# A change to a kernel

A Trainium2 kernel in raw Bass. Each change is traced through the code before it is run; then its result is given, and at the end why.

## The inputs

From the reference program:

~~~python
kernel_name = 'mk_gnn_preln_d4_gnn_r32_fa12d4'
~~~

The reference program's inputs, by name, type and shape:

~~~text
x: float32 [3125, 128]
src: int32 [100000]
dst: int32 [100000]
edge_attr_64: float32 [100000, 64]
edge_type_4: int32 [100000]
edge_weight: float32 [100000]
edge_weight1: float32 [100000, 1]
node_vec1: float32 [3125, 1]
L1_gnn_W: float32 [128, 128]
L1_gnn_att_src: float32 [8, 16]
L1_gnn_att_dst: float32 [8, 16]
L1_gnn_bias: float32 [128]
L2_gnn_W1: float32 [4, 128, 128]
L2_gnn_b1: float32 [128]
L2_gnn_W2: float32 [4, 128, 128]
L2_gnn_b2: float32 [128]
L2_gnn_W3: float32 [4, 128, 128]
L2_gnn_b3: float32 [128]
L3_gnn_Wq: float32 [128, 128]
L3_gnn_bq: float32 [128]
L3_gnn_Wk: float32 [128, 128]
L3_gnn_bk: float32 [128]
L3_gnn_Wv: float32 [128, 128]
L3_gnn_bv: float32 [128]
L3_gnn_We: float32 [64, 8]
L3_gnn_be: float32 [8]
L3_gnn_Wc1: float32 [1, 32]
L3_gnn_bc1: float32 [32]
L3_gnn_Wc2: float32 [32, 8]
L3_gnn_bc2: float32 [8]
L3_gnn_Wd1: float32 [1, 16]
L3_gnn_bd1: float32 [16]
L3_gnn_Wd2: float32 [16, 8]
L3_gnn_bd2: float32 [8]
L3_gnn_Wo: float32 [128, 128]
L3_gnn_bo: float32 [128]
L3_gnn_gamma: float32 [128]
L3_gnn_beta: float32 [128]
~~~

## The kernel

This version passes the check below. Parts that the changes do not touch are left out, as marked.

~~~python
import concourse.bass as bass
from concourse import mybir
from contextlib import ExitStack
F32 = mybir.dt.float32
I32 = mybir.dt.int32
BF16 = mybir.dt.bfloat16
ALU = mybir.AluOpType
ACT = mybir.ActivationFunctionType
AXX = mybir.AxisListType.X
P = 128
N = 3125
D = 128
W = -(-N // P)
NP = W * P
E = 100000
SB = 8
EC = -(-E // (P * 16)) * 16
TE = -(-E // P)
TILE_COLS = -(-TE // P) * P
# ... lines 20 to 22 left out
HEADS = 8
C = D // HEADS
# ... lines 25 to 28 left out
PSUM_BANK = 512
# ... lines 30 to 32 left out
T = TG * CH
SLOTS = T * P
L = TG * P
RS = 4
TYPES = 4
CAPS = (7, 3, 2, 2, 2, 2, 1, 1, 1, 1, 1, 1)
KD = len(CAPS)
S = sum(CAPS)
HT = -(-W * S // CH) * CH
TT = HT + T
BLOCK = TYPES * P
SHARES = 16
# ... lines 45 to 47 left out
THETA = (0.5, 0.3, 0.2, 0.1)
class Chain:
    def __init__(self, engine, sem):
        self.engine, self.sem, self.n = engine, sem, 0
    def __call__(self, instruction):
        instruction.then_inc(self.sem, 1)
        self.n += 1
        self.engine.wait_ge(self.sem, self.n)
class Core:
    def __init__(self, nc):
        self.nc, self.held, self.spent = nc, [], []
    def sb(self, ctx, name, shape, dt=F32):
        return ctx.enter_context(self.nc.sbuf_tensor(name, shape, dt))
    def sem(self, name):
        handle = self.nc.alloc_semaphore(name=name)
        self.held[-1].append(handle)
        return handle
# ... lines 65 to 74 left out
                def _(pool):
                    for handle in k.spent:
                        pool.sem_clear(handle)
# ... lines 78 to 81 left out
def in_one_block(k, *stages):
    with k.nc.Block() as block:
        engines = {"sync": block.sync, "gpsimd": block.gpsimd, "vector": block.vector,
                   "scalar": block.scalar, "tensor": block.tensor}
        for name in engines:
            bodies = [stage[name] for stage in stages if name in stage]
            if bodies:
                @engines[name]
                def _(engine):
                    for body in bodies:
                        body(engine)
def bc(ap, shape):
    return ap.to_broadcast(shape)
# ... lines 95 to 99 left out
def setup(k, io):
# ... lines 101 to 103 left out
    with nc.Block() as block:
        @block.sync
        def _(sp):
            full = N // P
            sp.wait_ge(s_v, 1)
            sp.dma_start(k.x[:, 0:full, :], rows_in(io["x"][0:full * P, :])).then_inc(s_load, 16)
            sp.dma_start(k.x[0:N - full * P, full, :], io["x"][full * P:N, :]).then_inc(s_load, 16)
            sp.wait_ge(s_load, 32)
        @block.gpsimd
        def _(pool):
            pool.iota(k.iota[:, :], [[1, P]], base=0, channel_multiplier=0,
                      allow_small_or_imprecise_dtypes=True).then_inc(s_io, 1)
            pool.iota(k.pid[:, :], [[1, 1]], base=0, channel_multiplier=1,
                      allow_small_or_imprecise_dtypes=True).then_inc(s_io, 1)
        @block.vector
        def _(v):
# ... lines 120 to 122 left out
            v.wait_ge(s_io, 2)
            v.tensor_scalar(k.ident[:, :], k.iota[:, :], k.pid[:, 0:1], None, ALU.is_equal).then_inc(s_id, 1)
            v.tensor_scalar(k.before[:, :], k.iota[:, :], k.pid[:, 0:1], None, ALU.is_gt).then_inc(s_id, 1)
            v.wait_ge(s_id, 2)
            v.tensor_copy(k.ident16[:, :], k.ident[:, :]).then_inc(s_id, 1)
# ... lines 128 to 134 stand in the diff
        stat = k.sb(ctx, f"{tag}_stat", [P, W, 6])
        root = k.sb(ctx, f"{tag}_root", [P, 2, W])
        s_v, s_var, s_std, s_ld = (k.sem(f"{tag}_{name}") for name in ("v", "var", "std", "loaded"))
        of = lambda n: stat[:, :, n]
        with nc.Block() as block:
            @block.vector
            def _(v):
                step = Chain(v, s_v)
                for w in range(W):
                    v.bn_stats(stat[:, w, :], src[:, w, :]).then_inc(s_v, 1)
# ... lines 145 to 153 left out
                step(v.reciprocal(root[:, 0, :], root[:, 1, :]))
                for w in range(W):
                    v.tensor_scalar(dst[:, w, :], src[:, w, :], stat[:, w, MEAN:MEAN + 1], root[:, 0, w:w + 1],
                                    ALU.subtract, ALU.mult).then_inc(s_v, 1)
                step.n += W
# ... lines 159 to 170 stand in the diff
                act.activation(root[:, 1, :], root[:, 0, :], ACT.Sqrt, bias=k.eps[:, 0:1],
                               scale=1.0 / D).then_inc(s_std, 1)
def load_by_edge(sp, tile, src, sem):
    full, some = 112, P - 1
    sp.dma_start(tile[0:full, :], src[0:full * EC].rearrange("(p e) -> p e", e=EC)).then_inc(sem, 16)
    sp.dma_start(tile[full:some, :], src[full * EC:some * EC].rearrange("(p e) -> p e", e=EC)).then_inc(sem, 16)
    sp.dma_start(tile[some:P, 0:E - some * EC], src[some * EC:E].rearrange("(p e) -> p e", p=1)).then_inc(sem, 16)
LOADS_BY_EDGE = 3
def load_tiles(sp, rows, src, sem):
    whole, more = TE // P * P, TE - 1
    sp.dma_start(rows[:, 0:TE // P, :], src[0:whole * P].rearrange("(c q e) -> q c e", q=P, e=P)).then_inc(sem, 16)
# ... lines 182 to 186 left out
def places(k, tag, ctx, key, buckets, pos, idle, whole_tiles, start=None, bank=0, ready=None, first=None, spread=None,
# ... lines 188 to 196 left out
    tiles = k.sb(ctx, f"{tag}_tiles", [P, buckets], I32)
# ... lines 198 to 205 left out
        step = Chain(v, s_v)
# ... lines 207 to 257 left out
    def tensor(pe):
        pe.wait_ge(s_count, buckets + 1)
        pe.matmul(k.ps[bank][:, 0:buckets], k.ones[:, :], count[:, :], start=True, stop=True)
        pe.matmul(k.ps[bank + 1][:, 0:buckets], k.before[:, :], count[:, :], start=True, stop=True)\
            .then_inc(s_sum, 1)
# ... lines 263 to 265 left out
    within, at = room[:, 0:EC], room[:, EC:2 * EC]
# ... lines 267 to 322 left out
    def tensor(pe):
        pe.wait_ge(s_diag, 1)
        pe.matmul(k.ps[6][:, 0:P], k.ones[:, :], diag[:, :], start=True, stop=True).then_inc(s_row, 1)
        pe.wait_ge(s_tail, W + 1)
        pe.wait_ge(s_link, 1)
        pe.matmul(k.ps[7][:, 0:W], diag[:, :], tail[:, :], start=True, stop=True).then_inc(s_base, 1)
    return {"ranks": ranks, "spread": spread, "tensor": tensor}
def send_edges(pool, s_out, rec, pos, table, base=0):
# ... lines 331 to 346 left out
    node, wgt, rows, rows1 = edges
# ... lines 348 to 350 left out
        dst = k.sb(ctx, "flag_dst", [P, EC])
        back = k.sb(ctx, "flag_back", [P, EC])
        steps_back = k.sb(ctx, "steps_back", [P, 1])
        s_z, s_dst, s_ld, s_cv, s_back, s_n = (k.sem("edge_pads_set"), k.sem("dst_loaded"), k.sem("edges_loaded"),
                                               k.sem("flag_v"), k.sem("steps_back_counted"),
                                               k.sem("steps_back_summed"))
        pads = slice(E - (P - 1) * EC, EC)
        last = P - 1
# ... lines 359 to 376 left out
        def tensor(pe):
            pe.wait_ge(s_back, 1)
            pe.matmul(k.ps[6][:, 0:1], k.ones[:, :], steps_back[:, 0:1], start=True, stop=True).then_inc(s_n, 1)
# ... lines 380 to 391 left out
            load_tiles(sp, rows[:, 1, :, :], io["dst"], s_ld)
            load_tiles(sp, rows[:, 0, :, :], io["src"], s_ld)
# ... lines 394 to 398 left out
    node, wgt, rows, rows1 = edges
# ... lines 400 to 403 left out
    sorted_i = [nc.dram_tensor(f"sorted_{name}", [P * EC], I32).ap() for name in ("src", "dst", "type")]
    sorted_f = [nc.dram_tensor(f"sorted_{name}", [P * EC], F32).ap() for name in ("weight", "weight1")]
    with ExitStack() as ctx:
        rec = k.sb(ctx, "sort_rec", [P, EC, F])
        dist = k.sb(ctx, "sort_dist", [P, EC])
# ... lines 409 to 411 left out
        tmp = k.sb(ctx, "sort_tmp", [P, EC], I32)
# ... lines 413 to 417 left out
        s_own, s_v, s_pos, s_list, s_back, s_kept, s_st, s_fin, s_z, s_w1 = (
            k.sem(f"sort_{name}") for name in ("own_made", "v", "places_made", "listed", "read_back", "kept",
                                               "stored", "reloaded", "dist_cleared", "dist_loaded"))
# ... lines 421 to 459 left out
        def tensor(pe):
            half["tensor"](pe)
            whole["tensor"](pe)
# ... lines 463 to 509 left out
    per = 2 * PAIRS * CHUNKS
# ... lines 511 to 516 left out
    s_z, s_w = k.sem("attr_cleared"), k.sem("attr_weights_loaded")
    s_at = [k.sem(f"attr_loaded{q}") for q in range(2)]
    s_tr, s_cp, s_mm, s_ev = (k.sem(f"attr_{name}") for name in ("transposed", "copied", "terms_done", "terms_kept"))
    s_st = [k.sem(f"attr_terms_stored{q}") for q in range(2)]
# ... lines 521 to 526 left out
    C7 = TILE_COLS // P
# ... lines 528 to 560 left out
    def tensor(pe, first, last):
        if first == 0:
            pe.wait_ge(s_w, 48)
            transposes(pe, 0)
        for c in range(first, last):
            if c + 1 < chunks:
                transposes(pe, c + 1)
            products(pe, c)
# ... lines 569 to 652 left out
        sp.nop(nofuse=True)
# ... lines 654 to 662 left out
    node, wgt, rows, rows1 = edges
# ... lines 664 to 666 left out
        tmp = k.sb(ctx, "src_tmp", [P, EC], I32)
# ... lines 668 to 691 left out
        s_hot, s_used, s_sum, s_row, s_back, s_crow, s_out = (
            k.sem(f"count_{name}") for name in ("hot", "used", "window_summed", "row_copied", "turned", "turn_kept",
                                                "stored"))
        s_sent = k.pool_dma_sems("src_sent")
        banks = [(b, b * PSUM_BANK, min(PSUM_BANK, NP - b * PSUM_BANK)) for b in range(-(-NP // PSUM_BANK))]
        B = len(banks)
        per = PSUM_BANK // P
        C7 = TILE_COLS // P
# ... lines 700 to 869 left out
        def sync(sp):
            attr["sync"](sp)
            sp.sem_inc(s_out, 16)
            with sp.Fori(0, W - KD) as b:
                sp.wait_ge(s_crow, (b + 2) * B)
                sp.nop(nofuse=True)
                sp.dma_start(k.counts[:, :, bass.ds(b * P + KD * P, P)].rearrange("w p d -> p w d"), crow[:, :, :])\
                    .then_inc(s_out, 16)
            sp.wait_ge(s_out, 16 * (W - KD) + 16)
# ... lines 879 to 886 left out
    def sync(sp):
        sp.wait_ge(s_p, 2)
        view = table.rearrange("(c p e) r -> c p e r", c=CH, e=TT // CH)
        for c in range(CH):
            sp.dma_start(view[c], pad[:, :, :]).then_inc(s_out, 16)
        sp.wait_ge(s_out, 16 * CH)
    return {"gpsimd": gpsimd, "sync": sync}
def dist_terms(k, io, ctx, dist):
    H1 = 16
    wd1 = k.sb(ctx, "wd1_all", [P, H1])
    bd1 = k.sb(ctx, "bd1_all", [P, H1])
    wd2 = k.sb(ctx, "wd2_all", [P, H1 * HEADS])
# ... lines 899 to 937 stand in the diff
    return ap.rearrange("p (g c) -> p g c", c=CH)
def visits(k, ctx, tiles):
    win = k.sb(ctx, "visit_window", [P, T])
    win_src = k.win_src
# ... lines 942 to 954 left out
    def vector(v):
        step = Chain(v, s_v)
# ... lines 957 to 962 left out
        for b in range(1, W):
            mask = past[:, b % 2, :]
# ... lines 965 to 987 left out
        loc = node[:, 0, :]
# ... lines 989 to 1004 left out
    tmp = k.sb(ctx, "last_tmp", [P, 3, W])
# ... lines 1006 to 1008 left out
        step = Chain(v, s_v)
# ... lines 1010 to 1030 left out
    def tensor(pe):
        pe.matmul(k.ps[7][:, 0:W], k.before[:, :], k.deg[:, :], start=True, stop=True)
        pe.matmul(k.ps[7][:, P:P + W], k.ones[:, :], k.deg[:, :], start=True, stop=True).then_inc(s_pe, 1)
    return {"vector": vector, "tensor": tensor}
def conservation(k, io, ctx):
    HC = 32
# ... lines 1037 to 1039 left out
    nv = k.sb(ctx, "cons_node_vec", [P, W, 1])
    hid = k.sb(ctx, "cons_hidden", [P, HC, W])
    s_z, s_ld, s_v, s_lin, s_sig = (k.sem("cons_cleared"), k.sem("cons_loaded"), k.sem("cons_v"),
# ... lines 1043 to 1045 left out
    loads = [(wc1[:, 0, :], flat("L3_gnn_Wc1")), (wc1[:, 1, :], io["L3_gnn_bc1"].partition_broadcast(P)),
             (wc2[:, :, :].rearrange("p a b -> p (a b)"), flat("L3_gnn_Wc2")),
             (bc2[:, :], io["L3_gnn_bc2"].partition_broadcast(P)),
             (nv[:, 0:full, :], rows_in(io["node_vec1"][0:full * P, :])),
             (nv[0:N - full * P, full, :], io["node_vec1"][full * P:N, :])]
    def sync(sp):
        sp.wait_ge(s_z, 1)
# ... lines 1053 to 1060 stand in the diff
        step(v.tensor_tensor(hid[:, :, :], bc(nv[:, :, 0].unsqueeze(1), wide), bc(wc1[:, 0, :].unsqueeze(2), wide),
                             ALU.mult))
        step(v.tensor_tensor(hid[:, :, :], hid[:, :, :], bc(wc1[:, 1, :].unsqueeze(2), wide), ALU.add))
        step(v.tensor_scalar(hid[:, :, :], hid[:, :, :], 0.0, None, ALU.max))
        step(v.tensor_copy(k.cons[:, :, :], bc(bc2[:, :].unsqueeze(2), [P, HEADS, W])))
        for j in range(HC):
            for hd in range(HEADS):
                if j > 0:
                    v.wait_ge(s_v, 4 + (j - 1) * HEADS + hd + 1)
                v.scalar_tensor_tensor(k.cons[:, hd, :], hid[:, j, :], wc2[:, j, hd:hd + 1], k.cons[:, hd, :],
                                       ALU.mult, ALU.add).then_inc(s_v, 1)
        v.wait_ge(s_v, 4 + HC * HEADS)
        v.nop(nofuse=True).then_inc(s_lin, 1)
    def scalar(act):
# ... lines 1075 to 1081 stand in the diff
    step(v.scalar_tensor_tensor(loc[:, 0:T], win[:, :], -float(P), buf[:, :, 1], ALU.mult, ALU.add))
    step(v.memset(loc[:, T:], -1.0))
    step(v.tensor_copy(extra[:, 0:T], buf[:, :, 2]))
    step(v.memset(extra[:, T:], 0.0))
    tile = win[0:1, :].rearrange("p (n g) -> p n g", g=G)
# ... lines 1087 to 1090 left out
@own_semaphores
def window_sums(k, tag, stream, shares, own_rows, sum_rows, own, sums, loads=(), stored=None, beside=None):
    steps = T // (R * G)
    with ExitStack() as ctx:
        zero = k.sb(ctx, f"{tag}_zero", [1, PSUM_BANK])
        hot = k.sb(ctx, f"{tag}_hot", [P, R, G, P])
        rows = k.sb(ctx, f"{tag}_rows", [P, R, G, D])
        s_z = k.sem(f"{tag}_zero_set")
        s_hot, s_used, s_row, s_msg = ([k.sem(f"{tag}_{name}{r}") for r in range(R)] for name in
                                       ("hot", "summed", "streamed", "messages"))
        s_node, s_ld = k.pool_dma_sems(f"{tag}_of_nodes", 1)[0], k.sem(f"{tag}_loads")
# ... lines 1102 to 1166 left out
class OwnRows:
    PARTS = 5
    def __init__(self, k, tag, loop, den, own, rows, bias):
        self.k, self.loop, self.den, self.own, self.rows, self.bias = k, loop, den, own, rows, bias
# ... lines 1171 to 1175 left out
        less, step = Chain(v, self.s_less), Chain(v, self.s_den)
# ... lines 1177 to 1187 left out
        k, U = self.k, W // self.PARTS
        at = slice(n * U, (n + 1) * U)
        mine = self.rows[:, at, :].rearrange("p w (h c) -> p w h c", c=C)
# ... lines 1191 to 1200 left out
def project(k, tag, src, weights, cols, keep, store=None):
    U = PSUM_BANK // P
# ... lines 1203 to 1206 left out
        s_tr, s_cp, s_mm, s_kept, s_out = (k.sem(f"{tag}_transposed"), k.sem(f"{tag}_copied"), k.sem(f"{tag}_product"),
                                           k.sem(f"{tag}_kept"), k.sem(f"{tag}_stored"))
        def scalar(act):
            for g, windows in enumerate(groups):
                act.wait_ge(s_tr, g + 1)
                if g >= 2:
                    act.wait_ge(s_mm, groups[g - 1][0])
                n = len(windows)
                act.copy(src_t[:, g % 2, 0:n, :], k.ps[g % 2][:, 0:n * P].rearrange("p (a b) -> p a b", b=P))\
                    .then_inc(s_cp, 1)
        def vector(v):
            for w in range(W):
                v.wait_ge(s_mm, w + 1)
                keep(v, w, k.ps[2 + w % K][:, 0:cols]).then_inc(s_kept, 1)
            v.wait_ge(s_kept, W)
# ... lines 1222 to 1238 left out
        def sync(sp):
            sent = []
            for windows in groups:
                sp.wait_ge(s_kept, windows[-1] + 1)
                for to, what in store(windows[0], windows[-1] + 1):
                    sp.dma_start(to, what).then_inc(s_out, 16)
                    sent.append(what)
            sp.wait_ge(s_out, 16 * len(sent))
# ... lines 1247 to 1251 left out
def vector_steps(k, tag, steps, loads=(), stores=()):
    nc = k.nc
    s_ld, s_v, s_st = k.sem(f"{tag}_loads"), k.sem(f"{tag}_v"), k.sem(f"{tag}_stores")
    done = {}
    with nc.Block() as block:
        @block.vector
        def _(v):
            step = Chain(v, s_v)
            if loads:
                v.wait_ge(s_ld, 16 * len(loads))
            if steps is not None:
                steps(v, step)
            done["n"] = step.n
        @block.sync
        def _(sp):
            for dst, src in loads:
                sp.dma_start(dst, src).then_inc(s_ld, 16)
            if stores and steps is not None:
                sp.wait_ge(s_v, done["n"])
            for dst, src in stores:
# ... lines 1272 to 1327 stand in the diff
        v.tensor_tensor(wall[:, :, 1:P], dst[:, :, 1:P], dst[:, :, 0:P - 1], ALU.not_equal).then_inc(s_wall, 1)
        v.tensor_tensor(wall[:, :, 0:1], dst[:, :, 0:1], last[:, :].unsqueeze(2), ALU.not_equal).then_inc(s_wall, 1)
        v.wait_ge(s_wall, 3)
        v.tensor_scalar(wall[:, :, :], wall[:, :, :], -BIG, None, ALU.mult).then_inc(s_wall, 1)
        for f in range(2):
            for c in range(C7):
                ins = v.tensor_scalar(mask[:, f, c, :], dst[:, c, :], end[:, f, c:c + 1], -BIG, ALU.not_equal, ALU.mult)
        ins.then_inc(s_wall, 1)
    def sync(sp):
        whole = T // P
        sp.wait_ge(s_wall, 5)
        for to, what in ((k.loc_rows, turned), (k.dst_rows, dst), (k.wall_rows, wall),
                         (k.end_rows[0], mask[:, 0, :, :]), (k.end_rows[1], mask[:, 1, :, :])):
            sp.dma_start(to[0:whole * P, :].rearrange("(c q) e -> q c e", q=P), what[:, 0:whole, :]).then_inc(s_st, 16)
# ... lines 1342 to 1348 stand in the diff
    def __init__(self, k, ctx, edge, wide):
        self.k, self.edge, self.wide = k, edge, wide
        self.first = [sum(CAPS[:b]) for b in range(KD + 1)]
        self.near = k.sb(ctx, "pair_staged", [P, 2, S, RS])
# ... lines 1353 to 1355 left out
        self.s_near, self.s_hot, self.s_used, self.s_kept = (
            k.sem(f"pair_{name}") for name in ("staged", "hot", "summed", "kept"))
        self.s_st = [k.sem(f"pair_stored{q}") for q in range(self.STORES)]
# ... lines 1359 to 1362 left out
    def bank(self, b):
# ... lines 1364 to 1375 left out
    def sums(self, pe, a, q, p):
# ... lines 1377 to 1400 left out
        sp.nop(nofuse=True)
# ... lines 1402 to 1412 left out
    at = 0
# ... lines 1414 to 1419 left out
def edge_rows(k, tag, table_src, cols_src, by_dst, cols_dst, consume, finish, turned, keep_rows=None, pick=None,
              picked=None, beside=None):
    steps = T // (R * G)
    AHEAD = R - 1
    with ExitStack() as ctx:
        a = k.sb(ctx, f"{tag}_by_src", [P, R, G, cols_src])
        st = k.sb(ctx, f"{tag}_st", [P, R, G], I32)
        loc = k.sb(ctx, f"{tag}_loc", [P, R, G * P], BF16)
# ... lines 1428 to 1430 left out
        s_st, s_loc, s_kept = ([k.sem(f"{tag}_{name}{r}") for r in range(R)] for name in ("staged", "loc_loaded", "kept"))
# ... lines 1432 to 1604 left out
    def __init__(self, k, tag, ctx, kept_from, top_from, mask=None):
        self.k, self.kept_from, self.top_from = k, kept_from, top_from
        self.wall = k.sb(ctx, f"{tag}_wall", [P, P + L + 1])
        self.top = k.sb(ctx, f"{tag}_top", [P, 1 + P + L])
        self.kept = k.sb(ctx, f"{tag}_kept", [P, P + L])
        self.mask = k.sb(ctx, f"{tag}_masks", [P, 2, L], BF16)[:, :, :] if mask is None else mask
        self.rows = k.sb(ctx, f"{tag}_rows", [1, 6, HEADS, CH])
# ... lines 1612 to 1633 left out
    def load(self, sp, i):
        rows = lambda table: table.rearrange("(c t) e -> t c e", c=CH)[bass.ds(i, 1), :, :]\
            .rearrange("a c e -> (a c) e").unsqueeze(1).to_broadcast([CH, HEADS, P])
        sp.wait_ge(self.s_wall, i * 16 + 16)
        sp.nop(nofuse=True)
        sp.dma_start(self.wall[:, bass.ds(i * P + P, P)], rows(self.k.wall_rows)).then_inc(self.s_wall, 16)
# ... lines 1640 to 1644 left out
        step = Chain(v, self.s_v)
# ... lines 1646 to 1652 left out
    def turn(self, pe, i, par):
        k = self.k
        pe.wait_ge(self.s_ready, i + 1)
        pe.wait_ge(self.s_kept, i + 1)
        pe.wait_ge(self.s_scan, i + 2)
        pe.nop(nofuse=True)
        pe.transpose(k.ps[6][:, 0:P], self.kept_from[:, 1 - par, :], k.ident[:, :])
        pe.transpose(k.ps[7][:, 0:P], self.top_from[:, (1 - par) % self.top_from.shape[1], :], k.ident[:, :]).then_inc(self.s_turned, 1)
# ... lines 1661 to 1672 left out
        step = Chain(v, self.s_carry)
        v.wait_ge(self.s_ends, 32)
        later, earlier = slice(1, CH), slice(0, CH - 1)
# ... lines 1676 to 1693 left out
        step = Chain(v, self.s_v)
        step.n = 3 + len({id(self.kept_from), id(self.top_from)})
# ... lines 1696 to 1702 left out
        both = lambda make: [make(f).then_inc(self.s_v, 1) for f in range(2)]
# ... lines 1704 to 1712 left out
        later, earlier = slice(1, CH), slice(0, CH - 1)
# ... lines 1714 to 1729 left out
        ins = v.tensor_copy(self.flat(VAL + f).rearrange("p (c h) -> p c h", h=HEADS),
                            self.rows[0:1, IN + f, :, :].rearrange("p h c -> p c h"))
# ... lines 1732 to 1734 left out
        self.k, self.turned, self.sums, self.to = k, turned, sums, Turned.PIECES
# ... lines 1736 to 1749 left out
        turned, step = self.turned, Chain(v, self.s_v)
# ... lines 1751 to 1759 left out
        rows = turned.rows
# ... lines 1761 to 1776 left out
        k, turned = self.k, self.turned
# ... lines 1778 to 1781 left out
class ToSlots:
    U = 3
    STEPS = TG // U
    def __init__(self, k, tag, src, dst, banks):
        self.k, self.src, self.dst, self.banks = k, src, dst.rearrange("p t h -> p (t h)"), banks
        self.s_tr, self.s_cp = k.sem(f"{tag}_turned_back"), k.sem(f"{tag}_by_slot")
    def turn(self, pe, n):
        U, PL = self.U, len(self.banks)
        if n >= PL:
            pe.wait_ge(self.s_cp, n - PL + 1)
        for u in range(U):
            ins = pe.transpose(self.k.ps[self.banks[n % PL]][:, u * P:(u + 1) * P],
                               self.src[:, (n * U + u) * P:(n * U + u + 1) * P], self.k.ident[:, :])
        ins.then_inc(self.s_tr, 1)
    def part(self, n):
        U = self.U
        return (self.dst[:, n * (U * P):(n + 1) * (U * P)], self.k.ps[self.banks[n % len(self.banks)]][:, 0:U * P])
    def take_by_scalar(self, act, n):
        act.wait_ge(self.s_tr, n + 1)
        act.copy(*self.part(n)).then_inc(self.s_cp, 1)
    def take_by_vector(self, v, n):
# ... lines 1803 to 1855 stand in the diff
    window = [b for b in range(KD) for _ in range(CAPS[b])]
    banks = [(c, c * PSUM_BANK, min(PSUM_BANK, COLS - c * PSUM_BANK)) for c in range(-(-COLS // PSUM_BANK))]
    B = len(banks)
    with ExitStack() as ctx:
        heavy = k.sb(ctx, "near_heavy", [P, W, S, RS])
        light = k.sb(ctx, "near_light", [P, T, RS])
        at = k.sb(ctx, "near_at", [P, 2, W, S], BF16)
        over = k.sb(ctx, "near_over", [P, 3, T])
        iota = k.sb(ctx, "near_iota", [P, P], BF16)
        wide = k.sb(ctx, "near_iota_wide", [P, NP], mybir.dt.float16)
# ... lines 1866 to 1871 left out
        s_ld, s_io, s_v, s_hot, s_used, s_over, s_oused, s_sum, s_row, s_add, s_deg = (
            k.sem(f"near_{name}") for name in ("list_loaded", "iota", "steps", "hot", "used", "over_hot", "over_used",
                                               "summed", "row_copied", "added", "degrees"))
        s_st = [k.sem(f"near_stored{q}") for q in range(2)]
# ... lines 1876 to 1973 left out
        def sync(sp):
# ... lines 1975 to 1979 left out
            def store(a, q, i):
                sp.wait_ge(s_row, a * B + 3 * B)
                sp.nop(nofuse=True)
                sp.dma_start(k.counts[bass.ds(a, 1), :, 0:COLS].rearrange("a p d -> (a p) d"), row[:, q, :])\
                    .then_inc(s_st[q], 16)
            over_src(sp, store)
            for q in range(2):
                sp.wait_ge(s_st[q], 16 * len(range(q, W, 2)) + 16)
# ... lines 1988 to 2040 stand in the diff
    wide = [P, W, D]
    SLOPE = 0.2
    AD = 2 * HEADS
    t_src = nc.dram_tensor("l1_by_src", [NP, D + HEADS], F32).ap()
    kept = nc.dram_tensor("l1_rows", [T // G, P, G, D], F32).ap()
    with ExitStack() as outer:
# ... lines 2047 to 2049 left out
        s_c = k.sem("l1_score_steps")
        turned = Turned(k, "l1_turned", outer, e, top)
        before = outer.enter_context(ExitStack())
        edge = k.sb(before, "pair_edges", [P, W * S, RS])
        pair_iota = k.sb(before, "pair_iota", [P, BLOCK])
        with ExitStack() as ctx:
# ... lines 2056 to 2059 left out
            loads = [(w[:, :], io["L1_gnn_W"]),
# ... lines 2061 to 2066 left out
            tmp = k.sb(ctx, "l1_tmp", [P, W, D])
# ... lines 2068 to 2078 left out
        slots = lambda ring, par, r: ring[:, par, r * G * HEADS:(r + 1) * G * HEADS].rearrange("p (g h) -> p g h", h=HEADS)
# ... lines 2080 to 2102 left out
                def vector(v):
                    shares.less(v)
                    shares.sum_up(v)
                    for n in range(ToSlots.STEPS):
                        to_den.take_by_vector(v, n)
                def scalar(act):
                    shares.exps(act)
                    for n in range(ToSlots.STEPS):
                        to_share.take_by_scalar(act, n)
                    for n in range(ToSlots.STEPS):
                        to_m.take_by_scalar(act, n)
# ... lines 2114 to 2123 left out
                def sync(sp):
                    sp.wait_ge(to_m.s_cp, ToSlots.STEPS)
                    sp.dma_start(rows_of(0), m).then_inc(s_st, 16)
                    sp.wait_ge(to_den.s_cp, ToSlots.STEPS)
                    sp.dma_start(rows_of(1), den).then_inc(s_st, 16)
# ... lines 2129 to 2144 left out
def layer_relational(k, io):
    nc = k.nc
    SLOPE = 0.01
    ROUNDS = 3
    U = PSUM_BANK // P
    RING = 6
    groups = [range(w, min(w + U, W)) for w in range(0, W, U)]
    STEPS = KD * len(groups)
    SUPERS = T // (R * G)
    slots = list(range(len(groups) - 1, STEPS - len(groups)))
    after = [slots[n * len(slots) // SHARES] for n in range(SHARES)]
    table = nc.dram_tensor("l2_table", [NP, TYPES * D], F32).ap()
# ... lines 2157 to 2235 left out
            def load(m):
                b, c = divmod(m % STEPS, len(groups))
                a0, a1 = groups[c][0], groups[c][-1] + 1
                if m >= RING:
                    sp.wait_ge(s_dense, m - RING + 1)
                sp.dma_start(ring[:, m % RING, 0:(a1 - a0) * BLOCK],
                             k.pairs[b, :, a0:a1, :].rearrange("p a c -> p (a c)")).then_inc(s_ld[m % RING], 16)
# ... lines 2243 to 2355 left out
def layer_attention(k, io, out):
    nc = k.nc
    t_q = nc.dram_tensor("l3_q", [NP, D], F32).ap()
    with ExitStack() as outer:
        t_h, t_x = (nc.dram_tensor(f"l3_{name}", [NP, D], F32).ap() for name in ("h", "x"))
# ... lines 2361 to 2447 left out
                def tensor(pe):
                    shares.ends_turned(pe)
                    pe.wait_ge(shares.s_sum, Turned.PIECES + 1)
                    for n in range(ToSlots.STEPS):
                        back.turn(pe, n)
                def sync(sp):
                    for a, b in zip(parts, parts[1:]):
                        sp.wait_ge(back.s_cp, b)
                        sp.dma_start(k.node_rows[1].rearrange("(p t) h -> p t h", p=P)[:, a * PART:b * PART, :],
                                     by_slot[:, a * PART:b * PART, :]).then_inc(s_st, 16)
                    for to, what in ((h, rows_in(t_h)), (x_rows, rows_in(t_x))):
                        sp.dma_start(to, what).then_inc(s_again, 16)
                    sp.wait_ge(s_again, 32)
# ... lines 2461 to 2576 left out
~~~

## The check

Each version is built for the chip and then run in the instruction-level simulator with its race detector on. The run must end, and the outputs must be finite and agree with the reference within bounds. A version can fail by a data race, a semaphore race, a deadlock, NaN or inf, wrong values, a read of memory that it has not written, or a refusal by the build. The simulator fills memory that was never written with NaN and refuses most reads of bytes that still belong to an earlier tile.

## Change 1, to the kernel above

~~~diff
--- before.py
+++ after.py
@@ -128,7 +128,7 @@
             v.wait_ge(s_id, 3)
             v.wait_ge(s_ones, 2)
 @own_semaphores
-def layernorm(k, tag, src, dst, relu=True, loads=()):
+def layernorm(k, tag, src, dst, relu=True, loads=(), ahead=None):
     nc = k.nc
     EVEN, ODD, MEAN, DIFF = 1, 4, 0, 3
     with ExitStack() as ctx:
@@ -159,12 +159,15 @@
                 v.wait_ge(s_v, step.n)
                 if relu:
                     step(v.tensor_scalar(dst[:, :, :], dst[:, :, :], 0.0, None, ALU.max))
-            if loads:
+            if loads or ahead is not None:
                 @block.sync
                 def _(sp):
+                    if ahead is not None:
+                        ahead(sp)
                     for to, what in loads:
                         sp.dma_start(to, what).then_inc(s_ld, 16)
-                    sp.wait_ge(s_ld, 16 * len(loads))
+                    if loads:
+                        sp.wait_ge(s_ld, 16 * len(loads))
             @block.scalar
             def _(act):
                 act.wait_ge(s_var, 1)
@@ -899,39 +902,40 @@
     bd2 = k.sb(ctx, "bd2_all", [P, HEADS])
     hid = k.sb(ctx, "dist_hidden", [P, 2, EC])
     dterm = k.sb(ctx, "dist_term", [P, HEADS, EC])
-    s_w, s_h, s_ac, s_st = (k.sem("dist_weights_loaded"), k.sem("hidden_ready"), k.sem("dist_steps"),
-                            k.sem("dist_stored"))
+    s_w, s_hid, s_ac, s_st = (k.sem("dist_weights_loaded"), k.sem("dist_hidden_made"), k.sem("dist_steps"),
+                              k.sem("dist_stored"))
     flat = lambda name: io[name].rearrange("a b -> (a b)").partition_broadcast(P)
     vec = lambda name: io[name].partition_broadcast(P)
     loads = [(wd1, flat("L3_gnn_Wd1")), (bd1, vec("L3_gnn_bd1")), (wd2, flat("L3_gnn_Wd2")), (bd2, vec("L3_gnn_bd2"))]
-    steps = HEADS * (H1 + 1)
+    def hidden(act, units):
+        for j in units:
+            if j == 0:
+                act.wait_ge(s_w, 16 * len(loads))
+            if j >= 2:
+                act.wait_ge(s_ac, HEADS * (j - 1))
+            act.activation(hid[:, j % 2, :], dist, ACT.Relu, bias=bd1[:, j:j + 1], scale=wd1[:, j:j + 1]).then_inc(s_hid, 1)
     def vector(v):
-        v.wait_ge(s_w, 16 * len(loads))
-        for h in range(HEADS):
-            v.tensor_copy(dterm[:, h, :], bc(bd2[:, h:h + 1], [P, EC])).then_inc(s_ac, 1)
-        done = HEADS
         for j in range(H1):
-            if j >= 2:
-                v.wait_ge(s_ac, HEADS * j)
-            v.tensor_scalar(hid[:, j % 2, :], dist, wd1[:, j:j + 1], bd1[:, j:j + 1],
-                            ALU.mult, ALU.add).then_inc(s_h, 1)
-            v.wait_ge(s_h, j * 2 + 1)
-            v.tensor_scalar(hid[:, j % 2, :], hid[:, j % 2, :], 0.0, None, ALU.max).then_inc(s_h, 1)
-            v.wait_ge(s_h, j * 2 + 2)
+            v.wait_ge(s_hid, j + 1)
             for h in range(HEADS):
-                v.wait_ge(s_ac, done - HEADS + 1)
-                v.scalar_tensor_tensor(dterm[:, h, :], hid[:, j % 2, :],
-                                       wd2[:, j * HEADS + h:j * HEADS + h + 1],
-                                       dterm[:, h, :], ALU.mult, ALU.add).then_inc(s_ac, 1)
-                done += 1
+                weight = wd2[:, j * HEADS + h:j * HEADS + h + 1]
+                if j == 0:
+                    ins = v.tensor_scalar(dterm[:, h, :], hid[:, 0, :], weight, bd2[:, h:h + 1], ALU.mult, ALU.add)
+                else:
+                    v.wait_ge(s_ac, (j - 1) * HEADS + h + 1)
+                    ins = v.scalar_tensor_tensor(dterm[:, h, :], hid[:, j % 2, :], weight, dterm[:, h, :],
+                                                 ALU.mult, ALU.add)
+                ins.then_inc(s_ac, 1)
     def load(sp):
         for to, what in loads:
             sp.dma_start(to[:, :], what).then_inc(s_w, 16)
     def store(sp):
-        sp.wait_ge(s_ac, steps)
+        sp.wait_ge(s_ac, HEADS * H1)
         sp.dma_start(k.dist_terms, dterm[:, :, :]).then_inc(s_st, 16)
+    def stored(sp):
         sp.wait_ge(s_st, 16)
-    return {"sync": load, "vector": vector}, {"sync": store}
+    return {"load": load, "vector": vector, "scalar": hidden, "store": store, "stored": stored, "units": H1,
+            "room": dterm[:, :, :].rearrange("p h e -> p (h e)"), "left": (s_st, 16)}
 def by_step(ap):
     return ap.rearrange("p (c g) -> p g c", c=CH)
 def in_loop_order(ap):
@@ -1053,8 +1057,9 @@
         with k.nc.allow_non_contiguous_dma(reason="one number for each node, once"):
             for dst, src in loads:
                 sp.dma_start(dst, src).then_inc(s_ld, 16)
+    def clear(v):
+        v.memset(nv[:, :, :], 0.0).then_inc(s_z, 1)
     def vector(v):
-        v.memset(nv[:, :, :], 0.0).then_inc(s_z, 1)
         v.wait_ge(s_ld, 16 * len(loads))
         step = Chain(v, s_v)
         wide = [P, HC, W]
@@ -1075,7 +1080,7 @@
         act.wait_ge(s_lin, 1)
         act.activation(k.cons[:, :, :], k.cons[:, :, :], ACT.Sigmoid).then_inc(s_sig, 1)
         act.wait_ge(s_sig, 1)
-    return {"sync": sync, "vector": vector, "scalar": scalar}
+    return {"sync": sync, "clear": clear, "vector": vector, "scalar": scalar}
 def list_steps(v, step, buf, index, loc, extra, win, win_i, packed):
     step(v.memset(index[:, T:], 0))
     step(v.tensor_copy(index[:, 0:T], buf[:, :, 0]))
@@ -1272,56 +1277,67 @@
                 sp.dma_start(dst, src).then_inc(s_st, 16)
             if stores:
                 sp.wait_ge(s_st, 16 * len(stores))
-def slot_rows(k, ctx):
+def slot_rows(k, ctx, room, left):
     C7 = -(-T // P)
     turned = k.sb(ctx, "loc_turned", [P, C7, P], BF16)
     beyond = k.sb(ctx, "loc_beyond", [R * G, P], BF16)
     dst = k.sb(ctx, "dst_turned", [P, C7, P])
     last = k.sb(ctx, "dst_tile_behind", [P, C7])
-    wall = k.sb(ctx, "walls_turned", [P, C7, P])
-    mask = k.sb(ctx, "end_masks_turned", [P, 2, C7, P], BF16)
-    chunk = k.sb(ctx, "chunk_ends", [P, 2, T])
+    chunk = room[:, 0:2 * T].rearrange("p (m t) -> p m t", m=2)
+    wall = room[:, 2 * T + C7 * P:2 * T + 2 * C7 * P].rearrange("p (c e) -> p c e", e=P)
+    mask = room[:, 2 * T:2 * T + C7 * P].bitcast(BF16).rearrange("p (m c e) -> p m c e", m=2, e=P)
     end = k.sb(ctx, "chunk_ends_by_tile", [P, 2, C7])
     s_tr, s_kept, s_set, s_wall, s_st = (k.sem(f"slots_{name}") for name in ("turned", "kept", "set", "walls", "stored"))
     per = PSUM_BANK // P
     wide = lambda c: min(P, T - c * P)
-    block = lambda bank, c, n: k.ps[bank + c // per][0:n, c % per * P:(c % per + 1) * P]
-    def tensor(pe):
-        pe.wait_ge(s_set, 6)
-        for bank, table in ((0, k.loc[:, 0:T]), (2, k.dst_f[:, 1:T + 1])):
-            for c in range(C7):
-                ins = pe.transpose(block(bank, c, wide(c)), table[:, c * P:c * P + wide(c)], k.ident[:, :])
-            ins.then_inc(s_tr, 1)
+    bank = k.ps[7]
+    batches = [(to, table, range(c, min(c + per, C7))) for to, table in ((turned, k.loc[:, 0:T]), (dst, k.dst_f[:, 1:T + 1]))
+               for c in range(0, C7, per)]
+    kept_by = [sum(len(cs) for _, _, cs in batches[:m]) for m in range(len(batches) + 1)]
+    ends_at = 2 * P
+    def turn(pe, m):
+        if m == 0:
+            pe.wait_ge(s_set, 6)
+        else:
+            pe.wait_ge(s_kept, kept_by[m])
+        _, table, cs = batches[m]
+        for n, c in enumerate(cs):
+            ins = pe.transpose(bank[0:wide(c), n * P:(n + 1) * P], table[:, c * P:c * P + wide(c)], k.ident[:, :])
+        ins.then_inc(s_tr, 1)
+    def turn_ends(pe, degrees):
+        pe.wait_ge(s_kept, kept_by[len(batches)])
+        degrees(pe)
+        col = lambda f, c: bank[0:wide(c), ends_at + f * C7 + c:ends_at + f * C7 + c + 1]
         for c in range(C7):
-            ins = pe.matmul(k.ps[4][0:wide(c), c:c + 1], k.dst_f[:, c * P:c * P + wide(c)], k.ident[:, P - 1:P],
-                            start=True, stop=True)
+            pe.matmul(col(0, c), k.dst_f[:, c * P:c * P + wide(c)], k.ident[:, P - 1:P], start=True, stop=True)
         for f, slot in ((0, 0), (1, P - 1)):
             for c in range(C7):
-                ins = pe.matmul(k.ps[4][0:wide(c), (1 + f) * C7 + c:(1 + f) * C7 + c + 1],
-                                chunk[:, f, c * P:c * P + wide(c)], k.ident[:, slot:slot + 1], start=True, stop=True)
+                ins = pe.matmul(col(1 + f, c), chunk[:, f, c * P:c * P + wide(c)], k.ident[:, slot:slot + 1],
+                                start=True, stop=True)
         ins.then_inc(s_tr, 1)
-        pe.wait_ge(s_kept, 2 * C7)
-        pe.wait_ge(s_wall, 1)
     def scalar(act):
-        for f, (bank, to) in enumerate(((0, turned), (2, dst))):
-            act.wait_ge(s_tr, f + 1)
-            for c in range(C7):
-                act.copy(to[0:wide(c), c, :], block(bank, c, wide(c))).then_inc(s_kept, 1)
-    def vector(v):
+        for m, (to, _, cs) in enumerate(batches):
+            act.wait_ge(s_tr, m + 1)
+            for n, c in enumerate(cs):
+                act.copy(to[0:wide(c), c, :], bank[0:wide(c), n * P:(n + 1) * P]).then_inc(s_kept, 1)
+    def ends_of_chunks(v):
         v.memset(beyond[:, :], -1.0).then_inc(s_set, 1)
         v.memset(dst[:, C7 - 1, :], -1.0).then_inc(s_set, 1)
         v.memset(last[:, C7 - 1:C7], -1.0).then_inc(s_set, 1)
         v.memset(end[:, :, C7 - 1:C7], -1.0).then_inc(s_set, 1)
         of_chunk = k.dst_f[:, 1:T + 1].rearrange("p (c g) -> p c g", c=CH)
+        v.wait_ge(*left)
         for f, g in ((0, 0), (1, TG - 1)):
             v.tensor_copy(chunk[:, f, :].rearrange("p (c g) -> p c g", c=CH),
                           bc(of_chunk[:, :, g:g + 1], [P, CH, TG])).then_inc(s_set, 1)
         v.wait_ge(s_set, 6)
-        v.wait_ge(s_tr, 3)
+    def walls(v):
+        v.wait_ge(s_tr, len(batches) + 1)
+        at = lambda f, c: bank[0:wide(c), ends_at + f * C7 + c:ends_at + f * C7 + c + 1]
         for c in range(C7):
-            v.tensor_copy(last[0:wide(c), c:c + 1], k.ps[4][0:wide(c), c:c + 1])
+            v.tensor_copy(last[0:wide(c), c:c + 1], at(0, c))
             for f in range(2):
-                ins = v.tensor_copy(end[0:wide(c), f, c:c + 1], k.ps[4][0:wide(c), (1 + f) * C7 + c:(1 + f) * C7 + c + 1])
+                ins = v.tensor_copy(end[0:wide(c), f, c:c + 1], at(1 + f, c))
         ins.then_inc(s_wall, 1)
         v.wait_ge(s_kept, 2 * C7)
         v.wait_ge(s_wall, 1)
@@ -1342,7 +1358,8 @@
             sp.dma_start(to[whole * P:T, :], what[0:T - whole * P, whole, :]).then_inc(s_st, 16)
         sp.dma_start(k.loc_rows[T:T + R * G, :], beyond[:, :]).then_inc(s_st, 16)
         sp.wait_ge(s_st, 16 * 11)
-    return {"tensor": tensor, "scalar": scalar, "vector": vector}, {"sync": sync}
+    return {"turn": turn, "batches": len(batches), "turn_ends": turn_ends, "scalar": scalar, "ends_of_chunks": ends_of_chunks,
+            "walls": walls, "sync": sync}
 class PairBlocks:
     STEPS, PARTS, RING, PLACES = 2, 2 * R, 4, 4
     STORES = KD // RING
@@ -1803,53 +1820,6 @@
         v.wait_ge(self.s_tr, n + 1)
         v.tensor_copy(*self.part(n)).then_inc(self.s_cp, 1)
 @own_semaphores
-def count_product(k, tag, rows, acc, before=(), after=()):
-    U = 4
-    with ExitStack() as ctx:
-        cnt = k.sb(ctx, f"{tag}_counts", [P, U, NP])
-        st = k.sb(ctx, f"{tag}_rows", [P, U, D])
-        sums = k.sb(ctx, f"{tag}_sums", [P, NP])
-        s_all, s_cp, s_tr, s_kept = (k.sem(f"{tag}_summed"), k.sem(f"{tag}_copied"), k.sem(f"{tag}_transposed"),
-                                     k.sem(f"{tag}_kept"))
-        s_ld, s_st, s_used = ([k.sem(f"{tag}_{name}{u}") for u in range(U)] for name in ("loaded", "staged", "used"))
-        banks = [(b, b * PSUM_BANK, min(PSUM_BANK, NP - b * PSUM_BANK)) for b in range(-(-NP // PSUM_BANK))]
-        per = PSUM_BANK // P
-        def sync(sp):
-            for w in range(W):
-                if w >= U:
-                    sp.wait_ge(s_used[w % U], w // U)
-                sp.dma_start(cnt[:, w % U, :], k.counts[w, :, :]).then_inc(s_ld[w % U], 16)
-        def scalar(act):
-            for w in range(W):
-                if w >= U:
-                    act.wait_ge(s_used[w % U], w // U)
-                act.copy(st[:, w % U, :], rows[:, w, :]).then_inc(s_st[w % U], 1)
-            act.wait_ge(s_all, 1)
-            for b, col, n in banks:
-                act.copy(sums[:, col:col + n], k.ps[b][:, 0:n]).then_inc(s_cp, 1)
-        def vector(v):
-            for b, col, n in banks:
-                v.wait_ge(s_tr, b + 1)
-                v.tensor_copy(acc[:, b * per:b * per + n // P, :],
-                              k.ps[b][:, 0:n].rearrange("p (w d) -> p w d", d=D)).then_inc(s_kept, 1)
-            v.wait_ge(s_kept, len(banks))
-        def tensor(pe):
-            for w in range(W):
-                u = w % U
-                pe.wait_ge(s_ld[u], (w // U + 1) * 16)
-                pe.wait_ge(s_st[u], w // U + 1)
-                for b, col, n in banks:
-                    ins = pe.matmul(k.ps[b][:, 0:n], st[:, u, :], cnt[:, u, col:col + n], start=w == 0,
-                                    stop=w == W - 1)
-                ins.then_inc(s_used[u] if w + 1 < W else s_all, 1)
-            for b, col, n in banks:
-                pe.wait_ge(s_cp, b + 1)
-                for w in range(n // P):
-                    ins = pe.transpose(k.ps[b][:, w * P:(w + 1) * P], sums[:, col + w * P:col + (w + 1) * P],
-                                       k.ident[:, :])
-                ins.then_inc(s_tr, 1)
-        in_one_block(k, *before, {"sync": sync, "scalar": scalar, "vector": vector, "tensor": tensor}, *after)
-@own_semaphores
 def near_counts(k):
     COLS, OVER = KD * P, 4
     first = [sum(CAPS[:b]) for b in range(KD + 1)]
@@ -1988,53 +1958,143 @@
         in_one_block(k, {"gpsimd": gpsimd, "vector": vector, "scalar": scalar, "tensor": tensor, "sync": sync})
 @own_semaphores
 def layer_filter(k, io, tiles, dist):
-    nc = k.nc
+    ROUNDS = len(THETA) - 1
+    U = 5
+    per = PSUM_BANK // P
+    banks = [range(w, min(w + per, W)) for w in range(0, W, per)]
+    ascending, descending = list(range(W)), list(range(W - 1, -1, -1))
+    of_src = [ascending, descending, ascending]
+    sum_order = [descending, ascending, ascending]
+    bank_order = [banks[::-1], banks, banks]
     with ExitStack() as ctx:
         h = k.sb(ctx, "l0_h", [P, W, D])
-        layernorm(k, "ln0", k.x, h)
-        scaled = k.sb(ctx, "l0_scaled", [P, W, D])
-        acc = k.sb(ctx, "l0_acc", [P, W, D])
-        tmp = k.sb(ctx, "l0_degree_tmp", [P, 4, W])
-        wide = [P, W, D]
-        s_c, s_s = k.sem("l0_clipped"), k.sem("l0_root")
-        s_n = k.sem("l0_deg_steps")
-        with nc.Block() as block:
-            @block.vector
-            def _(v):
-                v.tensor_scalar(tmp[:, 0, :], k.deg[:, :], 1.0, None, ALU.max).then_inc(s_c, 1)
-                v.wait_ge(s_s, 1)
-                step = Chain(v, s_n)
-                step(v.reciprocal(k.dinv[:, :], tmp[:, 1, :]))
-                step(v.tensor_scalar(k.no_edge[:, :], k.deg[:, :], 0.0, None, ALU.is_equal))
-                step(v.tensor_scalar(k.some_edge[:, :], k.deg[:, :], 0.0, None, ALU.is_gt))
-                step(v.tensor_tensor(k.dinv0[:, :], k.dinv[:, :], k.some_edge[:, :], ALU.mult))
-            @block.scalar
-            def _(act):
-                act.wait_ge(s_c, 1)
-                act.activation(tmp[:, 1, :], tmp[:, 0, :], ACT.Sqrt).then_inc(s_s, 1)
-        dinv = bc(k.dinv[:, :].unsqueeze(2), wide)
-        def first(v, step):
-            step(v.scalar_tensor_tensor(k.x[:, :, :], h[:, :, :], THETA[0], k.x[:, :, :], ALU.mult, ALU.add))
-            step(v.tensor_tensor(scaled[:, :, :], h[:, :, :], dinv, ALU.mult))
-        vector_steps(k, "l0_first", first)
-        for r in range(1, len(THETA)):
-            with ExitStack() as beside:
+        cnt = k.sb(ctx, "l0_counts", [P, U, NP])
+        scaled = k.sb(ctx, "l0_scaled", [P, 2, W, D])
+        tmp = k.sb(ctx, "l0_degree_tmp", [P, 2, W])
+        minus = k.sb(ctx, "l0_minus_dinv", [P, W])
+        s_clip, s_root, s_dinv, s_x, s_h, s_st, s_bank = (
+            k.sem(f"l0_{name}") for name in ("degrees_clipped", "degree_roots", "dinv_steps", "terms_added", "rows_updated",
+                                             "rows_scaled", "bank_summed"))
+        s_ld, s_used = ([k.sem(f"l0_counts_{name}{u}") for u in range(U)] for name in ("loaded", "used"))
+        terms = dist_terms(k, io, ctx, dist)
+        visit = visits(k, ctx, tiles)
+        slots = slot_rows(k, ctx, terms["room"], terms["left"])
+        rows_last = last_rows(k, ctx)
+        cons = conservation(k, io, ctx)
+        loads, uses, loaded, used = [], {}, [0] * U, [0] * U
+        held = [None] * U
+        for r in range(ROUNDS):
+            for n, w in enumerate(of_src[r]):
+                u = w % U
+                if held[u] != w:
+                    loads.append((r, w, used[u]))
+                    loaded[u] += 1
+                    held[u] = w
+                uses[r, w] = loaded[u]
+                if n + 1 < W:
+                    used[u] += 1
+        def load(sp, w, free):
+            if free:
+                sp.wait_ge(s_used[w % U], free)
+            sp.dma_start(cnt[:, w % U, :], k.counts[w, :, :]).then_inc(s_ld[w % U], 16)
+        def first_loads(sp):
+            for _, w, free in loads[:U]:
+                load(sp, w, free)
+            terms["load"](sp)
+        layernorm(k, "ln0", k.x, h, ahead=first_loads)
+        def sync(sp):
+            cons["sync"](sp)
+            for r in range(ROUNDS):
+                for n, (at, w, free) in enumerate(loads):
+                    if at == r and n >= U:
+                        load(sp, w, free)
                 if r == 1:
-                    before, after = dist_terms(k, io, beside, dist)
-                    count_product(k, f"l0_sum{r}", scaled, acc, [before], [after])
-                elif r == 2:
-                    count_product(k, f"l0_sum{r}", scaled, acc, [visits(k, beside, tiles)])
-                else:
-                    turned, stored = slot_rows(k, beside)
-                    count_product(k, f"l0_sum{r}", scaled, acc,
-                                  [turned, last_rows(k, beside), conservation(k, io, beside)], [stored])
-            def update(v, step):
-                step(v.tensor_tensor(acc[:, :, :], acc[:, :, :], dinv, ALU.mult))
-                step(v.tensor_tensor(h[:, :, :], h[:, :, :], acc[:, :, :], ALU.subtract))
-                step(v.scalar_tensor_tensor(k.x[:, :, :], h[:, :, :], THETA[r], k.x[:, :, :], ALU.mult, ALU.add))
-                if r + 1 < len(THETA):
-                    step(v.tensor_tensor(scaled[:, :, :], h[:, :, :], dinv, ALU.mult))
-            vector_steps(k, f"l0_update{r}", update)
+                    terms["store"](sp)
+            slots["sync"](sp)
+            terms["stored"](sp)
+        def scale(act, r, w):
+            act.activation(scaled[:, r % 2, w, :], h[:, w, :], ACT.Copy, scale=k.dinv[:, w:w + 1]).then_inc(s_st, 1)
+        def scalar(act):
+            act.wait_ge(s_clip, 1)
+            act.activation(tmp[:, 1, :], tmp[:, 0, :], ACT.Sqrt).then_inc(s_root, 1)
+            act.wait_ge(s_dinv, 1)
+            for w in of_src[0]:
+                scale(act, 0, w)
+                if w == 2:
+                    terms["scalar"](act, range(0, 2))
+            terms["scalar"](act, range(2, terms["units"]))
+            for r in range(1, ROUNDS):
+                for n, w in enumerate(w for bank in bank_order[r - 1] for w in bank):
+                    act.wait_ge(s_h, (r - 1) * W + n + 1)
+                    scale(act, r, w)
+            slots["scalar"](act)
+            cons["scalar"](act)
+        def update(v, r):
+            n = r * W
+            v.wait_ge(s_x, 1 + r * len(banks))
+            for p, bank in enumerate(bank_order[r]):
+                v.wait_ge(s_bank, r * len(banks) + p + 1)
+                for w in bank:
+                    v.scalar_tensor_tensor(h[:, w, :], k.psum[:, w * D:(w + 1) * D], minus[:, w:w + 1], h[:, w, :],
+                                           ALU.mult, ALU.add).then_inc(s_h, 1)
+                n += len(bank)
+                if r + 1 == ROUNDS:
+                    add_term(v, r, bank, n)
+            if r + 1 < ROUNDS:
+                for bank in banks:
+                    add_term(v, r, bank, n)
+        def add_term(v, r, bank, n):
+            mine = slice(bank[0], bank[-1] + 1)
+            v.wait_ge(s_h, n)
+            v.scalar_tensor_tensor(k.x[:, mine, :], h[:, mine, :], THETA[r + 1], k.x[:, mine, :], ALU.mult, ALU.add)\
+                .then_inc(s_x, 1)
+        def vector(v):
+            cons["clear"](v)
+            v.tensor_scalar(tmp[:, 0, :], k.deg[:, :], 1.0, None, ALU.max).then_inc(s_clip, 1)
+            v.wait_ge(s_root, 1)
+            step = Chain(v, s_dinv)
+            step(v.reciprocal(k.dinv[:, :], tmp[:, 1, :]))
+            step(v.tensor_scalar(minus[:, :], k.dinv[:, :], -1.0, None, ALU.mult))
+            step(v.tensor_scalar(k.no_edge[:, :], k.deg[:, :], 0.0, None, ALU.is_equal))
+            step(v.tensor_scalar(k.some_edge[:, :], k.deg[:, :], 0.0, None, ALU.is_gt))
+            step(v.tensor_tensor(k.dinv0[:, :], k.dinv[:, :], k.some_edge[:, :], ALU.mult))
+            v.scalar_tensor_tensor(k.x[:, :, :], h[:, :, :], THETA[0], k.x[:, :, :], ALU.mult, ALU.add).then_inc(s_x, 1)
+            terms["vector"](v)
+            update(v, 0)
+            visit["vector"](v)
+            update(v, 1)
+            slots["ends_of_chunks"](v)
+            cons["vector"](v)
+            slots["walls"](v)
+            rows_last["vector"](v)
+            update(v, 2)
+            v.wait_ge(s_x, 1 + ROUNDS * len(banks))
+        def tensor(pe):
+            for r in range(ROUNDS):
+                for n, w in enumerate(of_src[r]):
+                    u = w % U
+                    pe.wait_ge(s_ld[u], 16 * uses[r, w])
+                    staged = n if r == 0 else [w for bank in bank_order[r - 1] for w in bank].index(w)
+                    pe.wait_ge(s_st, r * W + staged + 1)
+                    mine = bank_order[r - 1] if n == 0 and r > 0 else bank_order[r]
+                    done = 0
+                    for p, bank in enumerate(mine):
+                        done += len(bank)
+                        if n == 0 and r > 0:
+                            pe.wait_ge(s_h, (r - 1) * W + done)
+                        for to in bank:
+                            ins = pe.matmul(k.psum[:, to * D:(to + 1) * D], cnt[:, u, to * P:(to + 1) * P],
+                                            scaled[:, r % 2, w, :], start=n == 0 and to == bank[0],
+                                            stop=n == W - 1 and to == bank[-1])
+                        if n == W - 1:
+                            ins.then_inc(s_bank, 1)
+                    if n < W - 1:
+                        ins.then_inc(s_used[u], 1)
+                    if r == ROUNDS - 1 and 4 <= n < 4 + 2 * slots["batches"] and n % 2 == 0:
+                        slots["turn"](pe, (n - 4) // 2)
+                    if r == ROUNDS - 1 and n == 4 + 2 * slots["batches"]:
+                        slots["turn_ends"](pe, rows_last["tensor"])
+        in_one_block(k, {"sync": sync, "gpsimd": visit["gpsimd"], "scalar": scalar, "vector": vector, "tensor": tensor})
 @own_semaphores
 def layer_gat(k, io):
     nc = k.nc
~~~

### Trace

1. Hunks, in order.
- `layernorm`: new `ahead`, run on sync before the loads; the wait on `s_ld` now stands only with loads.
- `dist_terms`: hidden units move to the scalar engine (`hid`, `s_hid`); vector weights them into `dterm`; `s_ac`, `store` and `stored` change; `dterm` is handed out as `room`.
- `conservation`: the memset of `nv` becomes `clear`.
- `slot_rows`: `chunk`, `wall` and `mask` become views of `room`; transposes go to `k.ps[7]` in batches; `turn_ends` and `walls` split off.
- `count_product` removed.
- `layer_filter`: one block, three rounds, PSUM sums by destination in `k.psum`, a 5-slot ring `cnt`, `scaled` with 2 halves, new semaphores.

2. Constants. W = 25, NP = 3200, `per` = 4, so `banks` is 7 ranges, the last `[24]`. The sums take 25*128 = 3200 columns: banks 0 to 5 whole and 128 columns of bank 6. Bank 7 stays free for `slot_rows`. `k.psum` is assigned in no printed line and the diff does not add it; `setup` is partly left out, so nothing is concluded from that.

3. Ring. Round 0 ascends: w=0..4 load with free 0, w=5 with free 1, w=24 with free 4 on slot 4. The last trip adds no use, so `used` is [5,5,5,5,4] and `held` is [20..24]. Round 1 descends: 24 is held, `uses` = 5, and its trip is n=0, so PE raises `s_used[4]` to 5. Slots 3 to 0 reach 6. Then w=19 loads slot 4 with free 5, which is the use by w=24 in round 1. Round 1 ends at w=0 without an increment, and round 2 finds 0..4 held. PE's `if n < W - 1: ins.then_inc(s_used[u], 1)` matches the Python count. No slot has two loads in flight, since each reload follows a use that waited for the earlier load.

4. Can loads left in flight by `first_loads` be harmed at the end of `layernorm`? They use `s_ld` and `s_w` of `layer_filter`'s list, not those of `layernorm`, and write only `cnt` and the weights. PE waits `16 * uses[r, w]`, the scalar engine waits 64 on `s_w`. `k.counts` was stored and waited for in `sort_and_count` (`sp.wait_ge(s_out, ...)`) and `near_counts` (`sp.wait_ge(s_st[q], ...)`).

5. Hidden units. Units 0 and 1 need no `s_ac`. Unit 2 rewrites `hid[:,0]` after `s_ac` 8, i.e. all 8 heads of unit 0; unit 15 waits 112, i.e. units 0..13. Vector waits `s_hid` j+1, and for head h of unit j waits `(j-1)*8+h+1`, its own last write of `dterm[:,h]`. The `j == 0` form starts from `bd2`, replacing the removed copies. `wd2` and `bd2` reach vector through `s_hid`, raised after the wait on `s_w`. Total 128 = `HEADS * H1`. Bias and scale as [P,1] operands of an activation are allowed by the Trainium skill's ScalarE page.

6. Scaling and degrees. `tmp` goes vector, scalar, vector through `s_clip` and `s_root`; scale waits `s_dinv` 1, the reciprocal. `ACT.Copy` with a per-partition `scale` is new in `layer_filter`; that page gives scale as an immediate or pointer operand without excepting Copy.

7. PSUM accumulation. At n=0, `start` is set only for `bank[0]`. By the Trainium skill's PSUM page this clears the bits of the whole 2 KiB bank, so the other three windows find clear bits and overwrite; later trips add. The output is counts^T times scaled rows, [dst, D], which is what the old transpose produced. `minus` is -dinv, so h - dinv*sum holds.

8. Round turnover. Round 0's last trip walks `bank_order[0]` = [24],[20..23],... and raises `s_bank` 1..7; `update(v,0)` waits 1..7 in the same order. At round 1, n=0, PE walks `bank_order[0]` and waits `s_h` 1, 5, 9, ..., 25 before overwriting each bank, so vector has read it. Index of w=24 is 0, `s_st` 26; w=23 is index 4, `s_st` 30; the scalar order is the same. Round 2 uses `bank_order[1]`, `s_h` 25+4 and so on. Are PE and vector ever in the same bank? Those waits exclude it.

9. Overwrites. `h` is updated in round 0 after `s_bank`, whose trip waited `s_st` 25, so all scales have read it. `update(v,r)` waits `s_x` 1+7r, covering the reads by `add_term`. `scaled` half 0 is rewritten in round 2 after `s_h` > 25, hence after PE's round 1, which follows round 0 in order. In round 2 `add_term` waits the running n. The last wait is 22 = 1 + 3*7.

10. Does reuse of `dterm` race with its store? The first write of `chunk` stands behind `v.wait_ge(*left)`, `s_st` 16, the DMA's full count. EC = 784, so `room` holds 6272 words. T is in left-out lines; 2T + 2*C7*128 fits for T up to about 1500. The bfloat16 view of C7*128 words gives exactly 2*C7*128 elements, disjoint from `chunk` and `wall`.

11. Bank 7. `turn(0)` waits `s_set` 6 (four memsets, two copies). Later turns wait `kept_by[m]`, raised by the scalar copies of the previous batch. `turn_ends` waits all copies, then degrees write columns 0..24 and 128..152 and the ends write 256 on. Vector reads only after `s_tr` = batches+1, set on the last matmul; `rows_last` follows `walls`, so its read cannot meet PE there. Each start clears bits of bank 7 only, where nothing accumulates.

12. Deadlock? Sync: `cons` loads need `s_z`, vector's first instruction; round 1 loads need PE, which needs `update(v,0)`, after `terms["vector"]`, fed by the scalar engine. The store comes after round 1's loads and before vector's wait on `left`, which follows `update(v,1)`. PE at n=4 of round 2 waits for `s_set`; the scalar engine has by then only round 2 scales, released by round 1's `s_h`. With C7 = 7 there are 4 batches, turns at n = 4, 6, 8, 10 and the ends at 12, all below 25. `walls` needs that and `s_kept`; `cons["scalar"]` waits `s_lin` from vector, which does not wait back. `slots["sync"]` waits `s_wall` 5: 1, 3, 4, 5. No cycle.

13. `visits` hands over only gpsimd and vector; its returned entries are left out. Space: `cnt` 64,000, `scaled` 25,600, `h` 12,800 and terms about 32,000 bytes, plus small ones; the full total cannot be formed from the printed lines.

14. Weighing. No printed wait fails and no fault was found. The riskiest new access is the write of `chunk` into `dterm`, closed by `v.wait_ge(*left)`; next is PE's n=0 overwrite, closed by `pe.wait_ge(s_h, (r - 1) * W + done)`. What remains is unseen: the space total, `k.psum`, and Copy with a pointer scale. The forecast is a pass.

Verdict before the run: it passes the check (chance of passing: 82 in 100).

### Result

The version passed the check. It also gave the right result on a Trainium2 chip.

## Why change 1 passed

A near version failed with a data race:

~~~text
PsumBankConflict: PSUM bank conflict (core 0): DVE READ(psum) and the earlier PE WRITE(psum) both use PSUM bank 7, partitions 0-31, and nothing orders them: the earlier instruction is PE instruction #5570 and engine DVE is only synchronized with PE instructions through #5568.
Prior Instruction I-17541 :  PE Matmult out=[dt.float32@psum_set+3712:[[4096, 128], [1, 25]]] in=[dt.float32@deg_set:[[25, 128], [1, 25]], dt.float32@ones_set:[[128, 128], [1, 128]]] start_tensor_calc=True stop_tensor_calc=True tile_size=(128, 128) tile_position=(0, 0)  update:S[last_degrees_summed]++1
[cut]
~~~

From that version to this one:

~~~diff
--- before.py
+++ after.py
@@ -1305,6 +1305,7 @@
             ins = pe.transpose(bank[0:wide(c), n * P:(n + 1) * P], table[:, c * P:c * P + wide(c)], k.ident[:, :])
         ins.then_inc(s_tr, 1)
-    def turn_ends(pe):
+    def turn_ends(pe, degrees):
         pe.wait_ge(s_kept, kept_by[len(batches)])
+        degrees(pe)
         col = lambda f, c: bank[0:wide(c), ends_at + f * C7 + c:ends_at + f * C7 + c + 1]
         for c in range(C7):
@@ -2093,6 +2094,5 @@
                         slots["turn"](pe, (n - 4) // 2)
                     if r == ROUNDS - 1 and n == 4 + 2 * slots["batches"]:
-                        slots["turn_ends"](pe)
-                        rows_last["tensor"](pe)
+                        slots["turn_ends"](pe, rows_last["tensor"])
         in_one_block(k, {"sync": sync, "gpsimd": visit["gpsimd"], "scalar": scalar, "vector": vector, "tensor": tensor})
 @own_semaphores
~~~

The place most easily broken is PSUM bank 7, which transposes, degree sums and chunk ends share. In `turn_ends`, `degrees(pe)` now runs before the ends' matmuls, and `ins.then_inc(s_tr, 1)` sits on the last of those. Vector's `v.wait_ge(s_tr, len(batches) + 1)` in `walls` therefore covers every PE write to the bank: the Trainium skill's TensorE page says matmuls start and complete in program order.

In the near version `rows_last["tensor"](pe)` came after `turn_ends`, so the two degree matmuls followed the increment. The message names the pair's PE side, #5570, which writes `psum_set+3712` (7*512 + 128, the `k.ps[7][:, P:P + W]` sum) and updates `last_degrees_summed`. DVE was synchronised only through #5568, likely the last ends matmul; its read is likely one of the `tensor_copy` reads in `walls`, as the message prints no DVE instruction.

The columns differ, 128 to 152 against 256 on, but that does not help. The deciding rule, in the message and on the skill's PSUM page, goes by bank and 32-partition quadrant: two engines there at once are a collision, an error on the chip. The near version on a chip: not run. After `walls`, PE writes bank 7 no more in this block.

The trace in hindsight. The forecast was right. Step 11 decided it: vector reads bank 7 only after `s_tr` = batches+1, "set on the last matmul", with the degrees written before.

Step 9 is false in "hence after PE's round 1": `s_h` 26 follows only `s_bank` 8, the first of seven banks in that round's last trip. Its conclusion stands, since round 1 reads half 1 of `scaled` and half 0 was last read in round 0.

"With C7 = 7" in step 12 rested on left-out lines; the removed code's bank layout allows at most 8, and 7 or 8 both give 4 batches. The bound on T in step 10 and the space in step 13 rested on left-out lines too.

The result settles `k.psum`, the space and the Copy activation with a per-partition scale.

To carry over. When several PE producers are moved into one PSUM bank, check that each PE write to it, in the 32-partition quadrants that another engine reads, is either covered by a wait which that engine has passed before reading or itself waits for that read, even where the columns are disjoint.
